# A change to a kernel

A Trainium2 kernel in raw Bass. Each change is traced through the code before it is run; then its result is given, and at the end why.

## The inputs

From the reference program:

~~~python
kernel_name = 'mk_perceiver_d1_seqx_r4_85c551'
~~~

The reference program's inputs, by name, type and shape:

~~~text
x: float32 [64, 32, 256]
ctx_1024: float32 [64, 257, 256]
L0_xattn_Wq: float32 [256, 256]
L0_xattn_bq: float32 [256]
L0_xattn_Wk: float32 [256, 256]
L0_xattn_bk: float32 [256]
L0_xattn_Wv: float32 [256, 256]
L0_xattn_bv: float32 [256]
L0_attn_Wq: float32 [256, 256]
L0_attn_bq: float32 [256]
L0_attn_Wk: float32 [256, 256]
L0_attn_bk: float32 [256]
L0_attn_Wv: float32 [256, 256]
L0_attn_bv: float32 [256]
L0_attn_Wo: float32 [256, 256]
L0_attn_bo: float32 [256]
L0_ffn_gate_W: float32 [256, 8]
L0_ffn_W1: float32 [8, 256, 512]
L0_ffn_b1: float32 [8, 512]
L0_ffn_W2: float32 [8, 512, 256]
L0_ffn_b2: float32 [8, 256]
~~~

## The kernel

This version passes the check below. Parts that the changes do not touch are left out, as marked.

~~~python
from contextlib import ExitStack
import numpy as np
import concourse.bass as bass
from concourse import mybir
ALU = mybir.AluOpType
ACT = mybir.ActivationFunctionType
AX = mybir.AxisListType
F32 = mybir.dt.float32
BF16 = mybir.dt.bfloat16
I32 = mybir.dt.int32
U32 = mybir.dt.uint32
P = 128
B, T, D = 64, 32, 256
S = 257
H, DH = 16, 16
E, HID = 8, 512
N = B * T
GB = P // T
G = N // P
DC = D // P
SK = (S - 1) // P
HC = P // DH
HQ = P // T
TOP = 2
TILES = (N * TOP - E) // P + E
LOOK = 8
# ... lines 27 to 32 stand in the diff
LN_EPS = 1e-5
MASKED = -1e30
C_IDENT = 0
# ... lines 36 to 41 left out
C_TOKEN = C_FIRST + E
C_TILE = C_TOKEN + TOP * 2
C_FULL = C_TILE + TABLE
C_EARLIER = C_FULL + N // P
C_UP_TO = C_EARLIER + P
C_END = C_UP_TO + E * E
# ... lines 48 to 68 left out
    slots = np.zeros((SLOTS, 3), np.int32)
# ... lines 70 to 72 left out
class Group:
    def __init__(self, i, c):
        self.i, self.c, self.p = i, c, c % 2
    def count(self, before=0):
        return self.i * 2 + (self.c + 1 - before)
    def visits(self):
        return self.i + (self.c // 2 + 1)
    def index(self):
        return self.i * 2 + self.c
class Tile:
    def __init__(self, i, c):
        self.i, self.c, self.pair, self.ring, self.slot = i, c, c % 2, c % RING, c % LOOK
    def index(self):
        return self.i * LOOK + self.c
    def count(self, before=0):
        return self.i * LOOK + (self.c + 1 - before)
# ... lines 89 to 92 left out
    def pair_visits(self, before=0):
        return self.i * (LOOK // 2) + (self.c // 2 + 1 - before)
    def ahead(self, n):
# ... lines 96 to 104 stand in the diff
            step(t, *(t.ahead(k) for k in (1, 2, RING)))
    for n in range(whole * LOOK, TILES):
        t = Tile(n // LOOK, n % LOOK)
        step(t, *(t.ahead(k) if n + k < TILES else None for k in (1, 2, RING)))
def wait(engine, semaphore, value):
    if not (isinstance(value, int) and value <= 0):
        engine.wait_ge(semaphore, value)
# ... lines 112 to 128 stand in the diff
        engine.sem_inc(passed, 1)
def perceiver_layer(nc, x, ctx, consts, slots_init, xWq, xbq, xWk, xbk, xWvT, xbv, WqT, bq, WkT, bk, WvT, bv, WoT, bo,
# ... lines 131 to 133 left out
    with ExitStack() as stack:
        slots = nc.dram_tensor("slots", (SLOTS, 3), I32, kind="Internal").ap()
        choice_rows = nc.dram_tensor("choice_rows", (TOP * N + SLOTS, D), F32, kind="Internal").ap()
        normed_rows = nc.dram_tensor("normed_rows", (N + P, D), F32, kind="Internal").ap()
        def sb(name, shape, dt=F32):
            return stack.enter_context(nc.sbuf_tensor(name, shape, dt))
        def ps(name, shape=(P, 512), dt=F32):
            return stack.enter_context(nc.psum_tensor(name, list(shape), dt))
        def sem(name):
            return stack.enter_context(nc.semaphore(name))
        cst = sb("cst", [P, C_END])
        ident = cst[:, C_IDENT:C_IDENT + P]
# ... lines 146 to 167 left out
        ctx_in = sb("ctx_in", [P, 2, GB, SK, D])
# ... lines 169 to 194 left out
        k_heads = sb("k_heads", [P, DC, GB, HC * T])
# ... lines 196 to 214 left out
        top_gates = sb("top_gates", [P, 8])
        top_experts = sb("top_experts", [P, 8], U32)
        top_expert = sb("top_expert", [P, TOP])
        top_sum = sb("top_sum", [P, 2])
        chosen = sb("chosen", [P, TOP, E])
        routed = sb("routed", [P, E], BF16)
        routed_before = sb("routed_before", [P, 2, E], BF16)
        earlier = sb("earlier", [P, P], BF16)
        ones = sb("ones", [P, P], BF16)
# ... lines 224 to 238 stand in the diff
        tile_row = sb("tile_row", [1, 2, TABLE])
        table = sb("table", [1, 2, TABLE], I32)
# ... lines 241 to 247 stand in the diff
        widths = (RING * D, 2 * D, 2 * D, 2 * HID, 2 * HID)
        xg, xgT, exp_out, hid, hid_relu = (reused[:, sum(widths[:n]):sum(widths[:n + 1])] for n in range(len(widths)))
        xg = xg.rearrange("p (t d) -> p t d", t=RING)
        xgT = xgT.rearrange("p (t c n) -> p t c n", t=2, c=DC)
        exp_out = exp_out.rearrange("p (t d) -> p t d", t=2)
        hid = hid.rearrange("p (t c n) -> p t c n", t=2, c=HID // P)
        hid_relu = hid_relu.rearrange("p (t c n) -> p t c n", t=2, c=HID // P)
        exp_scaled = sb("exp_scaled", [P, 2, D])
        choices = w1[:].rearrange("p e c n -> p (e c n)").rearrange("p (k g d) -> p k g d", k=TOP, g=G)
        turn = [ps("turn0"), ps("turn1")]
        xa = [ps("xa0"), ps("xa1")]
# ... lines 259 to 264 stand in the diff
        out_stored = sem("out_stored")
        ones_set, power_set, fused, fused_copied, fused_bias, bias_copied = (
            sem(n) for n in ("ones_set", "power_set", "fused", "fused_copied", "fused_bias", "bias_copied"))
        names = ("stats1 mv1 eps1 rstd1 xn1 xn1T_ps xn1T_ready x_bv_ready qbk0 qbk_ready qkT_ps qkT_ready "
# ... lines 269 to 272 left out
                 "att_scale_ready attT_ps attT_ready y_ps y_ready yT_ps yT_ready o_ps x2_ready "
                 "stats3 mv3 eps3 rstd3 xn3_ready x3_ready "
# ... lines 275 to 286 stand in the diff
        choice_loaded = [sem(f"choice_loaded{n}") for n in range(COMBINE)]
        dve_passed, pool_passed, pe_passed = sem("dve_passed"), sem("pool_passed"), sem("pe_passed")
        s = {n: sem(n) for n in names.split()}
# ... lines 290 to 292 left out
        def load_choice(engine, k, q):
            rows = choice_rows[k * N + q * GC * P:k * N + (q + 1) * GC * P]
            engine.dma_start(choices[:, k, q * GC:(q + 1) * GC], rows.rearrange("(g p) d -> p g d", p=P)).then_inc(choice_loaded[q], 16)
        @block.sync
        def _(sp):
# ... lines 298 to 336 left out
            def load_expert(a):
                src, w, weights_in = (W1, w1, w1_in) if a.p == 0 else (W2, w2, w2_in)
                e = bass.ds(a.i + a.c // 2, 1)
                sp.dma_start(w[:, e].rearrange("p e c n -> p (e c) n"), src[e].rearrange("e (c p) n -> p (e c) n", p=P)).then_inc(weights_in, 16)
                if a.p == 1:
                    sp.dma_start(b2_rows[:, e].rearrange("p e n -> p (e n)"), b2[e].broadcast_to([P, D])).then_inc(exp_b_in, 16)
            def slot(a, b, d, c, f):
                run((store, d))
                if a is not None and not (isinstance(a.i, int) and a.index() + 2 >= G):
# ... lines 346 to 361 stand in the diff
                    sp.wait_ge(scattered_out[t.pair], t.pair_visits() * 16)
                    load_ids(t.ahead(LOOK), first_slot(t.ahead(LOOK)))
            for n in range(TILES, TABLE):
                sp.wait_ge(ids_loaded[n % LOOK], 16 * (TABLE // LOOK))
            for n in (TILES - 2, TILES - 1):
                sp.wait_ge(scattered_out[n % 2], Tile(0, n).pair_visits() * 16)
# ... lines 368 to 375 left out
        def _(pool):
# ... lines 377 to 384 left out
            def rstd_of(g, n):
                pool.wait_ge(s[f"mv{n}"], g.count())
                nc.gpsimd.tensor_tensor(var_eps[:, n - 1], mean_var[:, n - 1, 1:2], eps[:], ALU.add).then_inc(s[f"eps{n}"], 1)
                pool.wait_ge(s[f"eps{n}"], g.count())
                nc.gpsimd.tensor_tensor(rstd[:, n - 1], var_eps[:, n - 1], power[:], ALU.pow).then_inc(s[f"rstd{n}"], 1)
# ... lines 390 to 408 left out
            def residual3(d):
                pool.wait_ge(s["xn3_ready"], d.count())
                nc.gpsimd.tensor_tensor(x3[:, bass.ds(d.index(), 1)], x2[:, d.p].unsqueeze(1), xn3[:, d.p].unsqueeze(1), ALU.add).then_inc(s["x3_ready"], 1)
            def scatter(c):
                if isinstance(c.i, int) and c.index() == 0:
                    pool.wait_ge(slots_empty, 16)
                pool.wait_ge(s["row_ready"], c.count())
# ... lines 416 to 445 stand in the diff
            act.wait_ge(fused, 1)
            nc.scalar.activation(wqk[:], xa[0][:].rearrange("p (c d) -> p c d", c=DC), ACT.Copy, scale=SCALE).then_inc(fused_copied, 1)
            def copy_out(dst, bank, cols, ready, done, g):
                act.wait_ge(s[ready], g.count())
                nc.scalar.copy(dst, bank[:, 0:cols]).then_inc(s[done], 1)
# ... lines 451 to 511 left out
            def slot(a, b, d, c, f):
                run((norm1T, a), (norm3T, c), (self_weightsT, d), (queries, a), (norm2T, b), (gates_exp, c), (self_yT, d),
                    (cross_exp, a), (values, b), (cross_probsT, a), (key_heads, b), (lambda g: turned(g, 0), f),
# ... lines 515 to 523 stand in the diff
            def current_w1(t):
                e = act.value_load(table[0:1, 0, bass.ds(t.index(), 1)], min_val=0, max_val=E - 1)
                wait(act, s["hid_ps"], t.count(2))
# ... lines 527 to 539 stand in the diff
            for q in range(COMBINE):
                load_choice(act, 1, q)
        @block.vector
        def _(dve):
# ... lines 544 to 548 left out
            def mean_of(g, n):
                wait_apart(dve, s[f"stats{n}"], g.count(), dve_passed)
                nc.vector.bn_aggr(mean_var[:, n - 1], stats[:, n - 1]).then_inc(s[f"mv{n}"], 1)
# ... lines 552 to 596 left out
            def weights_sum(c):
# ... lines 598 to 600 left out
                nc.vector.reciprocal(top_sum[:, 1:2], top_sum[:, 0:1]).then_inc(s["top_recip"], 1)
            def chosen_rows(c):
                dve.wait_ge(s["top_expert_ready"], c.count())
                for k in range(TOP):
                    nc.vector.tensor_scalar(chosen[:, k], cst[:, C_EXPERT:C_EXPERT + E], top_expert[:, k:k + 1], None,
                                            ALU.is_equal).then_inc(s["chosen_ready"], 1)
            def routed_rows(c):
# ... lines 608 to 623 stand in the diff
                for k in range(TOP):
                    nc.vector.tensor_tensor_reduce(out=own_place[:, k], in0=chosen[:, k], in1=places[:], scale=1.0, scalar=0.0,
# ... lines 626 to 632 stand in the diff
                    dve.wait_ge(sw_in, 16 * 8)
                dve.wait_ge(s["qk_ps"], b.count())
                rotated(b, sa[0], D, 1, kT, "kT_ready")
                rotated(b, sa[0], 0, 0, qT, "qT_ready")
            def key_heads(b):
# ... lines 638 to 651 left out
            def value_heads(b, n):
                dve.wait_ge(s["vrep_ps"], b.count(1) * 2 + (n + 1))
                nc.vector.tensor_tensor(
                    v_heads[:, 2 * n:2 * n + 2, :, :, 0:DH].rearrange("p b c h w -> p (b c) h w"),
                    sa[1][:].rearrange("p (c h w) -> p c h w", h=HQ, w=DH),
                    vhead_mask.unsqueeze(1).unsqueeze(3).broadcast_to([P, 2 * H // HQ, HQ, DH]), ALU.mult).then_inc(s["v_heads_ready"], 1)
# ... lines 658 to 705 left out
            def slot(a, b, d, c, f):
                run((logits_rows, c), (self_sums, d), (self_scaled, d), (logits_largest, c), (gate_sum_of, c), (gates_of, c),
                    (largest_gates, c), (cross_largest, a), (norm1, f), (cross_bias, a), (largest_experts, c), (weights_sum, c),
                    (chosen_rows, c), (keys_queries, b), (self_end, d), (key_heads, b), (lambda g: value_heads(g, 0), b),
                    (norm3, d), (cross_sum, a), (cross_mix, a), (lambda g: mean_of(g, 1), f), (lambda g: mean_of(g, 3), d),
                    (self_masked, b), (routed_rows, c), (self_largest, b), (lambda g: value_heads(g, 1), b), (slot_rows, c),
# ... lines 712 to 747 stand in the diff
                e = expert_of(t)
                dve.wait_ge(s["hid_ps"], t.count())
                nc.vector.tensor_tensor(hid[:, t.pair].unsqueeze(1), xa[t.pair][:].rearrange("p (e c n) -> p e c n", e=1, c=HID // P),
                                        b1_cols[:, bass.ds(e, 1)].unsqueeze(3).broadcast_to([P, 1, HID // P, P]), ALU.add).then_inc(s["hid_biased"], 1)
# ... lines 752 to 764 stand in the diff
                part = slice(q * GC, (q + 1) * GC)
                dve.wait_ge(choice_loaded[q], 16 * TOP)
                nc.vector.tensor_tensor(choices[:, 0, part], choices[:, 0, part], choices[:, 1, part], ALU.add).then_inc(s["first_added"], 1)
                dve.wait_ge(s["first_added"], q + 1)
                nc.vector.tensor_tensor(x3[:, part], x3[:, part], choices[:, 0, part], ALU.add).then_inc(s["combined"], 1)
        @block.tensor
        def _(pe):
            mm = nc.tensor.matmul
            def transposes(bank, src, n=DC):
                for c in range(n):
                    last = nc.tensor.transpose(bank[:, c * P:(c + 1) * P], src[:, c * P:(c + 1) * P], ident)
                return last
# ... lines 777 to 841 left out
            def logits_rows(c):
# ... lines 843 to 846 left out
                for k in range(DC):
                    last = mm(gp[0:E, 2 * P:3 * P], gate_w[:, k], xn3T[:, k], start=(k == 0), stop=(k == DC - 1))
                last.then_inc(s["logitsT_ps"], 1)
            def logits(c):
                wait_apart(pe, s["logitsT_ready"], c.count(), pe_passed)
                nc.tensor.transpose(gp[:, 3 * P:3 * P + E], logitsT[:], ident[0:E, 0:E]).then_inc(s["logits_ps"], 1)
            def ranks(c):
                wait(pe, s["routed_sum"], c.count(1))
# ... lines 855 to 861 stand in the diff
                for k in range(DC):
                    for j in range(GB):
                        last = mm(xa[0][T * j:T * j + T, 0:S], qkT[:, k, T * j:T * j + T], ctxT[:, a.p, j, k],
                                  start=(k == 0), stop=(k == DC - 1), tile_position=(0, T * j))
                last.then_inc(s["scores"], 1)
            def cross_probsT(a):
# ... lines 868 to 886 left out
            def spread_values(b, n):
                if n == 0:
                    pe.wait_ge(s["vT_ready"], b.count())
                else:
                    pe.wait_ge(s["v_heads_ready"], b.count(1) * 2 + 1)
                for j in range(2):
                    for k in range(DC):
                        last = nc.tensor.transpose(sa[1][:, j * D + k * P:j * D + (k + 1) * P],
                                                   vT[:, k, 2 * n + j].rearrange("p r t -> p (r t)"), ident)
                last.then_inc(s["vrep_ps"], 1)
# ... lines 897 to 922 left out
            def self_out(d):
                pe.wait_ge(s["yT_ready"], d.count())
                for k in range(DC):
                    last = mm(sa[2][:, 0:D], yT[:, k], w_o[:, k], start=(k == 0), stop=(k == DC - 1))
                last.then_inc(s["o_ps"], 1)
            def slot(a, b, d, c, f):
                run((norm1T, a), (norm3T, c), (self_weightsT, d), (queries, a), (logits_rows, c), (self_mix, d), (norm2T, b),
                    (logits, c), (cross_scores, a), (self_yT, d), (projections, b), (self_out, d), (cross_probsT, a),
                    (lambda g: turn_context(g, 0), f), (lambda g: spread_values(g, 0), b), (cross_mix, a), (self_scores, b),
# ... lines 932 to 956 stand in the diff
                if after is not None:
                    turn_rows(after)
# ... lines 959 to 969 stand in the diff
           L0_ffn_gate_W, L0_ffn_W1, L0_ffn_b1, L0_ffn_W2, L0_ffn_b2):
    from concourse import bacc
# ... lines 972 to 991 left out
~~~

## The check

Each version is built for the chip and then run in the instruction-level simulator with its race detector on. The run must end, and the outputs must be finite and agree with the reference within bounds. A version can fail by a data race, a semaphore race, a deadlock, NaN or inf, wrong values, a read of memory that it has not written, or a refusal by the build. The simulator fills memory that was never written with NaN and refuses most reads of bytes that still belong to an earlier tile. The race detector takes semaphore waits and drains, with what follows from them, as order. Queue order serves between TensorE's matmuls and transposes, except in the row-tile case below; on another engine it does not order a compute instruction's write after an earlier compute instruction's read, whatever the distance. It also counts as data races, when nothing orders them, two engines on one PSUM bank and 32-partition quadrant, reads included; two matmuls from different row tiles of one tiling mode into one bank and quadrant; and two Pool instructions in which different Q7 cores both read or both write the same 16 partitions, the cores being counted from each operand's start partition. A wait on an engine's compute instruction covers its earlier compute instructions. Most reads of SBUF or PSUM bytes last written under another tensor's name are refused, padding included.

## Change 1, to the kernel above

~~~diff
--- before.py
+++ after.py
@@ -27,6 +27,9 @@
 RING = 4
 TABLE = -(-TILES // LOOK) * LOOK
 SLOTS = E * N + TABLE * P
+EARLY = LOOK
+EARLY_GROUPS = 12
+LATE = TABLE - EARLY
 COMBINE = 8
 GC = G // COMBINE
 ROPE_BASE = 10000.0
@@ -96,9 +99,6 @@
         return Tile(self.i, self.c + n)
 def tiles(engine, step):
     whole = (TILES - RING) // LOOK
-    for c in range(LOOK):
-        t = Tile(0, c)
-        step(t, *(t.ahead(k) for k in (1, 2, RING)))
     with engine.Fori(1, whole) as i:
         for c in range(LOOK):
             t = Tile(i, c)
@@ -112,17 +112,20 @@
 def pipeline(engine, slot):
     def groups(i, u, known):
         return [Group(i, u - lag) if not known or 0 <= 2 * i + u - lag < G else None for lag in (0, 1, 2, 3, -1)]
-    for t in range(4):
+    for t in range(6):
         slot(*groups(t // 2, t % 2, True))
-    with engine.Fori(2, G // 2 - 1) as i:
+    with engine.Fori(3, G // 2 - 1) as i:
         for u in range(2):
             slot(*groups(i, u, False))
-    for t in range(G - 2, G + 3):
-        slot(*groups(t // 2, t % 2, True))
+    slot(*groups((G - 2) // 2, (G - 2) % 2, True))
+def group(n):
+    return Group(n // 2, n % 2)
+def early(n):
+    return Tile(0, n)
 def run(*steps):
-    for step, group in steps:
-        if group is not None:
-            step(group)
+    for step, which in steps:
+        if which is not None:
+            step(which)
 def wait_apart(engine, semaphore, value, passed):
     wait(engine, semaphore, value)
     if not isinstance(value, int):
@@ -224,15 +227,18 @@
         places = sb("places", [P, E])
         own_place = sb("own_place", [P, TOP, E])
         place = sb("place", [P, TOP])
-        place_slot = sb("place_slot", [P, TOP], I32)
+        place_slot = sb("place_slot", [P, 2, TOP], I32)
         token = sb("token", [P, TOP, 2])
-        slot_row = sb("slot_row", [P, TOP, 3], I32)
+        slot_row = sb("slot_row", [P, 2, TOP, 3], I32)
         counts = sb("counts", [1, E])
         started = sb("started", [1, E, N // P])
         tile_count = sb("tile_count", [1, E])
         up_to = sb("up_to", [1, E, E])
         tile_end = sb("tile_end", [1, E])
         row_skip = sb("row_skip", [1, E])
+        early_count = sb("early_count", [1, E])
+        early_gain = sb("early_gain", [1, E])
+        tile_start = sb("tile_start", [1, LATE])
         passed = sb("passed", [1, TABLE, E])
         passed_rows = sb("passed_rows", [1, TABLE, E])
         tile_expert = sb("tile_expert", [1, 2, TABLE])
@@ -241,7 +247,7 @@
         w1 = sb("w1", [P, E, DC, HID])
         w2 = sb("w2", [P, E, HID // P, D])
         b1_cols = sb("b1_cols", [P, E, HID // P])
-        w1_now = k_heads[:].rearrange("p c b k -> p (c b k)").rearrange("p (t c n) -> p t c n", t=2, c=DC)
+        w1_now = ctx_in[:, 0].rearrange("p b s d -> p (b s d)").rearrange("p (t c n) -> p t c n", t=2, c=DC)
         b2_rows = sb("b2_rows", [P, E, D])
         ids = sb("ids", [P, LOOK, 3], I32)
         reused = ctxT[:].rearrange("p g b c s -> p (g b c s)")
@@ -259,6 +265,10 @@
         sa = [ps("sa0"), ps("sa1"), ps("sa2")]
         gp = ps("gp")
         exp_bank = [sa[2], gp]
+        def turn_bank(t):
+            return turn[0] if isinstance(t.i, int) and t.index() < EARLY else turn[t.pair]
+        def down_bank(t):
+            return turn[1] if isinstance(t.i, int) and t.index() < EARLY else exp_bank[t.pair]
         consts_in, xw_in, xb_in, sw_in, rows_in = (sem(n) for n in ("consts_in", "xw_in", "xb_in", "sw_in", "rows_in"))
         x_loaded = [sem("x_loaded0"), sem("x_loaded1")]
         ctx_loaded = [sem("ctx_loaded0"), sem("ctx_loaded1")]
@@ -275,12 +285,12 @@
                  "xn3T_ps xn3T_ready logitsT_ps logitsT_ready logits_ps logit_bias_ready gate_exp_ready "
                  "gate_recip gates_ready top_gates_ready top_index top_expert_ready chosen_ready routed_ready "
                  "routed_sum rank_ps places_ready place_ready place_slot_ready top_sum_ready top_recip row_ready token_ready "
-                 "counts_ps table_step table_ready "
+                 "table_step table_ready "
                  "xgT_ps xgT_ready w1_ready hid_ps hid_biased hid_ready exp_ps exp_out_ready exp_scaled_ready first_added combined")
         rows_stored = [sem("rows_stored0"), sem("rows_stored1")]
         slots_empty, spare_set, spare_stored, gate_in, w1_in, w2_in, exp_b_in, tri_ready = (
             sem(n) for n in ("slots_empty", "spare_set", "spare_stored", "gate_in", "w1_in", "w2_in", "exp_b_in", "tri_ready"))
-        scattered = sem("scattered")
+        scattered = [sem("scattered0"), sem("scattered1")]
         ids_loaded = [sem(f"ids_loaded{n}") for n in range(LOOK)]
         gathered = [sem(f"gathered{n}") for n in range(RING)]
         scattered_out = [sem("scattered_out0"), sem("scattered_out1")]
@@ -346,16 +356,20 @@
                     load(Group(a.i, a.c + 2))
                 run((load_expert, a))
             pipeline(sp, slot)
-            sp.wait_ge(s["table_ready"], 1)
             def first_slot(t):
                 return sp.value_load(table[0:1, 1, bass.ds(t.index(), 1)], min_val=0, max_val=SLOTS - P)
             def load_ids(t, first):
                 sp.dma_start(ids[:, t.slot], slots[bass.ds(first, P)]).then_inc(ids_loaded[t.slot], 16)
-            first = first_slot(Tile(0, 0))
-            sp.wait_ge(scattered, 16 * TOP * G)
-            load_ids(Tile(0, 0), first)
-            for n in range(1, LOOK):
-                load_ids(Tile(0, n), first_slot(Tile(0, n)))
+            run((store, group(13)), (load_expert, group(15)))
+            sp.wait_ge(s["table_ready"], 1)
+            for sm in scattered:
+                sp.wait_ge(sm, 16 * TOP * EARLY_GROUPS // 2)
+            for n in range(EARLY):
+                load_ids(early(n), first_slot(early(n)))
+            run((store, group(14)), (store, group(15)))
+            sp.wait_ge(s["table_ready"], 2)
+            for sm in scattered:
+                sp.wait_ge(sm, 16 * TOP * G // 2)
             with sp.Fori(0, (TABLE - LOOK) // LOOK) as i:
                 for c in range(LOOK):
                     t = Tile(i, c)
@@ -416,30 +430,49 @@
                 wait_apart(pool, s["place_slot_ready"], c.count(), pool_passed)
                 for k in range(TOP):
                     nc.gpsimd.indirect_dma_start(
-                        out=slots, out_offset=bass.IndirectOffsetOnAxis(ap=place_slot[:, k:k + 1], axis=0),
-                        in_=slot_row[:, k], in_offset=None).then_inc(scattered, 16)
+                        out=slots, out_offset=bass.IndirectOffsetOnAxis(ap=place_slot[:, c.p, k:k + 1], axis=0),
+                        in_=slot_row[:, c.p, k], in_offset=None).then_inc(scattered[c.p], 16)
             def slot(a, b, d, c, f):
                 run((key_heads, b), (lambda g: rstd_of(g, 1), f), (lambda g: rstd_of(g, 3), d), (less_largest, b), (residual3, d),
                     (residual1, f), (lambda g: rstd_of(g, 2), a), (residual2, a), (scatter, c))
             pipeline(pool, slot)
-            for sm in rows_stored:
-                pool.wait_ge(sm, 16 * (G // 2))
-            pool.wait_ge(spare_stored, 16)
             def gather(t):
+                is_early = isinstance(t.i, int) and t.index() < EARLY
+                rows = normed_rows[0:EARLY_GROUPS * P] if is_early else normed_rows
                 wait_apart(pool, ids_loaded[t.slot], t.slot_visits() * 16, pool_passed)
                 nc.gpsimd.indirect_dma_start(
-                    out=xg[:, t.ring], out_offset=None, in_=normed_rows,
+                    out=xg[:, t.ring], out_offset=None, in_=rows,
                     in_offset=bass.IndirectOffsetOnAxis(ap=ids[:, t.slot, 0:1], axis=0)).then_inc(gathered[t.ring], 16)
-            for n in range(RING):
-                gather(Tile(0, n))
-            def step(t, following, after, ahead):
-                if ahead is not None:
-                    pool.wait_ge(s["xgT_ps"], t.count())
-                    gather(ahead)
+            def gather_after(t):
+                pool.wait_ge(s["xgT_ps"], t.count())
+                gather(t.ahead(RING))
+            def scatter_out(t):
                 wait_apart(pool, s["exp_scaled_ready"], t.count(), pool_passed)
                 nc.gpsimd.indirect_dma_start(
                     out=choice_rows, out_offset=bass.IndirectOffsetOnAxis(ap=ids[:, t.slot, 2:3], axis=0),
                     in_=exp_scaled[:, t.pair], in_offset=None).then_inc(scattered_out[t.pair], 16)
+            run((key_heads, group(14)), (lambda g: rstd_of(g, 3), group(13)), (less_largest, group(14)), (residual3, group(13)))
+            for sm in rows_stored:
+                pool.wait_ge(sm, 16 * (EARLY_GROUPS // 2))
+            pool.wait_ge(spare_stored, 16)
+            pool.wait_ge(s["scores"], G - 1)
+            for n in range(RING):
+                gather(early(n))
+            run((lambda g: rstd_of(g, 2), group(15)), (residual2, group(15)), (scatter, group(12)))
+            run((key_heads, group(15)), (lambda g: rstd_of(g, 3), group(14)), (less_largest, group(15)), (residual3, group(14)),
+                (gather_after, early(0)), (scatter, group(13)), (scatter_out, early(0)), (gather_after, early(1)))
+            run((lambda g: rstd_of(g, 3), group(15)), (residual3, group(15)), (scatter_out, early(1)), (gather_after, early(2)),
+                (scatter, group(14)))
+            run((scatter_out, early(2)), (gather_after, early(3)), (scatter, group(15)), (scatter_out, early(3)),
+                (scatter_out, early(4)), (scatter_out, early(5)))
+            for sm in rows_stored:
+                pool.wait_ge(sm, 16 * (G // 2))
+            run((gather_after, early(4)), (gather_after, early(5)), (scatter_out, early(6)), (gather_after, early(6)),
+                (scatter_out, early(7)), (gather_after, early(7)))
+            def step(t, following, after, ahead):
+                if ahead is not None:
+                    gather_after(t)
+                scatter_out(t)
             tiles(pool, step)
         @block.scalar
         def _(act):
@@ -515,9 +548,11 @@
                     (lambda g: turned(g, 1), f), (cross_mixT, a), (lambda g: turned(g, 2), f), (lambda g: turned(g, 3), f),
                     (self_exp, b), (turned_last, f))
             pipeline(act, slot)
-            def step(t, following, after, ahead):
+            def relu(t):
                 act.wait_ge(s["hid_biased"], t.count())
                 nc.scalar.activation(hid_relu[:, t.pair], hid[:, t.pair], ACT.Relu).then_inc(s["hid_ready"], 1)
+            def step(t, following, after, ahead):
+                relu(t)
                 if after is not None:
                     current_w1(after)
                     expert_xT(after)
@@ -527,13 +562,23 @@
                 nc.scalar.copy(w1_now[:, t.pair].unsqueeze(1), w1[:, bass.ds(e, 1)]).then_inc(s["w1_ready"], 1)
             def expert_xT(t):
                 act.wait_ge(s["xgT_ps"], t.count())
-                nc.scalar.copy(xgT[:, t.pair], turn[t.pair][:, 0:D].rearrange("p (c t) -> p c t", c=DC)).then_inc(s["xgT_ready"], 1)
+                nc.scalar.copy(xgT[:, t.pair], turn_bank(t)[:, 0:D].rearrange("p (c t) -> p c t", c=DC)).then_inc(s["xgT_ready"], 1)
+            run((norm1T, group(15)), (norm3T, group(12)), (self_weightsT, group(13)), (queries, group(15)), (norm2T, group(14)),
+                (gates_exp, group(12)), (self_yT, group(13)), (cross_exp, group(15)), (values, group(14)), (cross_probsT, group(15)),
+                (key_heads, group(14)), (cross_mixT, group(15)), (self_exp, group(14)))
             act.wait_ge(w1_in, E * 16)
             act.wait_ge(s["table_ready"], 1)
-            current_w1(Tile(0, 0))
-            current_w1(Tile(0, 1))
-            expert_xT(Tile(0, 0))
-            expert_xT(Tile(0, 1))
+            run((current_w1, early(0)), (expert_xT, early(0)), (current_w1, early(1)), (expert_xT, early(1)))
+            run((norm3T, group(13)), (self_weightsT, group(14)), (norm2T, group(15)), (gates_exp, group(13)), (self_yT, group(14)),
+                (relu, early(0)), (values, group(15)), (key_heads, group(15)), (current_w1, early(2)), (expert_xT, early(2)),
+                (self_exp, group(15)), (relu, early(1)), (current_w1, early(3)), (expert_xT, early(3)))
+            run((norm3T, group(14)), (self_weightsT, group(15)), (gates_exp, group(14)), (self_yT, group(15)),
+                (relu, early(2)), (current_w1, early(4)), (expert_xT, early(4)))
+            run((norm3T, group(15)), (relu, early(3)), (current_w1, early(5)), (gates_exp, group(15)), (expert_xT, early(5)),
+                (relu, early(4)), (current_w1, early(6)), (expert_xT, early(6)), (relu, early(5)), (current_w1, early(7)),
+                (expert_xT, early(7)), (relu, early(6)))
+            act.wait_ge(s["table_ready"], 2)
+            run((current_w1, early(8)), (relu, early(7)), (expert_xT, early(8)), (current_w1, early(9)), (expert_xT, early(9)))
             tiles(act, step)
             for n in (TILES - 2, TILES - 1):
                 act.wait_ge(scattered_out[n % 2], Tile(0, n).pair_visits() * 16)
@@ -608,16 +653,20 @@
                 dve.wait_ge(s["chosen_ready"], c.count() * TOP)
                 nc.vector.tensor_tensor(routed[:], chosen[:, 0], chosen[:, 1], ALU.add).then_inc(s["routed_ready"], 1)
             def slot_rows(c):
-                wait(dve, scattered, c.count(1) * (16 * TOP))
+                wait(dve, scattered[c.p], (c.visits() - 1) * (16 * TOP))
                 dve.wait_ge(s["top_recip"], c.count())
-                nc.vector.tensor_scalar(slot_row[:, :, 1].bitcast(F32), top_gates[:, 0:TOP], top_sum[:, 1:2], None, ALU.mult)
-                nc.vector.tensor_copy(slot_row[:, :, 0:3:2], token[:]).then_inc(s["row_ready"], 1)
+                nc.vector.tensor_scalar(slot_row[:, c.p, :, 1].bitcast(F32), top_gates[:, 0:TOP], top_sum[:, 1:2], None, ALU.mult)
+                nc.vector.tensor_copy(slot_row[:, c.p, :, 0:3:2], token[:]).then_inc(s["row_ready"], 1)
                 dve.wait_ge(s["routed_ready"], c.count())
                 nc.vector.tensor_tensor(routed_before[:, 1 - c.p], routed_before[:, c.p], routed[:], ALU.add).then_inc(s["routed_sum"], 1)
                 dve.wait_ge(s["row_ready"], c.count())
                 nc.vector.tensor_scalar(token[:], token[:], float(P), None, ALU.add).then_inc(s["token_ready"], 1)
             def gate_places(c):
                 dve.wait_ge(s["rank_ps"], c.count())
+                if isinstance(c.i, int) and c.index() == EARLY_GROUPS - 1:
+                    nc.vector.tensor_scalar(counts[:], gp[0:1, 3 * P + 2 * E:3 * P + 3 * E], 1.0 - P, None, ALU.add).then_inc(s["table_step"], 1)
+                if isinstance(c.i, int) and c.index() == G - 1:
+                    nc.vector.tensor_copy(counts[:], gp[0:1, 3 * P + 2 * E:3 * P + 3 * E]).then_inc(s["table_step"], 1)
                 nc.vector.tensor_tensor(places[:], gp[:, 3 * P + E:3 * P + 2 * E], cst[:, C_FIRST:C_FIRST + E], ALU.add).then_inc(s["places_ready"], 1)
             def own_places(c):
                 dve.wait_ge(s["places_ready"], c.count())
@@ -626,7 +675,7 @@
                                                    op0=ALU.mult, op1=ALU.add, accum_out=place[:, k:k + 1]).then_inc(s["place_ready"], 1)
             def own_slots(c):
                 dve.wait_ge(s["place_ready"], c.count() * TOP)
-                nc.vector.tensor_copy(place_slot[:], place[:]).then_inc(s["place_slot_ready"], 1)
+                nc.vector.tensor_copy(place_slot[:, c.p], place[:]).then_inc(s["place_slot_ready"], 1)
             nc.vector.tensor_copy(token[:], cst[:, C_TOKEN:C_TOKEN + TOP * 2].rearrange("p (k c) -> p k c", k=TOP)).then_inc(s["token_ready"], 1)
             def keys_queries(b):
                 if isinstance(b.i, int) and b.index() == 0:
@@ -712,36 +761,54 @@
                     (gate_places, c), (normed3, d), (normed1, f), (cross_end, a), (norm2, a), (bias_score, f), (bias_score_end, f),
                     (lambda g: mean_of(g, 2), a), (own_places, c), (own_slots, c), (normed2, a))
             pipeline(dve, slot)
-            dve.wait_ge(s["counts_ps"], 1)
-            nc.vector.tensor_copy(counts[:], sa[0][0:1, 0:E]).then_inc(s["table_step"], 1)
-            dve.wait_ge(s["table_step"], 1)
-            nc.vector.tensor_tensor(started[:], counts[:].unsqueeze(2).broadcast_to([1, E, N // P]),
-                                    cst[0:1, C_FULL:C_FULL + N // P].unsqueeze(1).broadcast_to([1, E, N // P]),
-                                    ALU.is_gt).then_inc(s["table_step"], 1)
-            dve.wait_ge(s["table_step"], 2)
-            nc.vector.tensor_reduce(tile_count[:], started[:], AX.X, ALU.add).then_inc(s["table_step"], 1)
-            dve.wait_ge(s["table_step"], 3)
-            nc.vector.tensor_tensor(up_to[:], tile_count[:].unsqueeze(1).broadcast_to([1, E, E]),
-                                    cst[0:1, C_UP_TO:C_UP_TO + E * E].rearrange("p (a b) -> p a b", a=E), ALU.mult).then_inc(s["table_step"], 1)
-            dve.wait_ge(s["table_step"], 4)
-            nc.vector.tensor_reduce(tile_end[:], up_to[:], AX.X, ALU.add).then_inc(s["table_step"], 1)
-            nc.vector.tensor_scalar(row_skip[:], tile_count[:], -float(P), float(N), ALU.mult, ALU.add).then_inc(s["table_step"], 1)
-            dve.wait_ge(s["table_step"], 5)
-            tile_number = cst[0:1, C_TILE:C_TILE + TABLE]
-            nc.vector.tensor_tensor(passed[:], tile_number.unsqueeze(2).broadcast_to([1, TABLE, E]),
-                                    tile_end[:].unsqueeze(1).broadcast_to([1, TABLE, E]), ALU.is_ge).then_inc(s["table_step"], 1)
-            dve.wait_ge(s["table_step"], 7)
-            nc.vector.tensor_tensor(passed_rows[:], passed[:], row_skip[:].unsqueeze(1).broadcast_to([1, TABLE, E]),
-                                    ALU.mult).then_inc(s["table_step"], 1)
-            nc.vector.tensor_reduce(tile_expert[:, 0], passed[:], AX.X, ALU.add).then_inc(s["table_step"], 1)
-            dve.wait_ge(s["table_step"], 8)
-            nc.vector.tensor_reduce(tile_row[:, 0], passed_rows[:], AX.X, ALU.add).then_inc(s["table_step"], 1)
-            dve.wait_ge(s["table_step"], 10)
-            nc.vector.tensor_scalar(table[:, 0], tile_expert[:, 0], float(E - 1), None, ALU.min)
-            nc.vector.scalar_tensor_tensor(out=table[:, 1], in0=tile_number, scalar=float(P), in1=tile_row[:, 0],
-                                           op0=ALU.mult, op1=ALU.add).then_inc(s["table_ready"], 1)
-            dve.wait_ge(s["table_ready"], 1)
-            dve.wait_ge(exp_b_in, (E + HID // P) * 16)
+            tile_number = cst[0:1, C_TILE:C_TILE + LATE]
+            def tiles_of_experts(done):
+                dve.wait_ge(s["table_step"], done + 1)
+                nc.vector.tensor_tensor(started[:], counts[:].unsqueeze(2).broadcast_to([1, E, N // P]),
+                                        cst[0:1, C_FULL:C_FULL + N // P].unsqueeze(1).broadcast_to([1, E, N // P]),
+                                        ALU.is_gt).then_inc(s["table_step"], 1)
+                dve.wait_ge(s["table_step"], done + 2)
+                nc.vector.tensor_reduce(tile_count[:], started[:], AX.X, ALU.add).then_inc(s["table_step"], 1)
+                dve.wait_ge(s["table_step"], done + 3)
+                nc.vector.tensor_tensor(up_to[:], tile_count[:].unsqueeze(1).broadcast_to([1, E, E]),
+                                        cst[0:1, C_UP_TO:C_UP_TO + E * E].rearrange("p (a b) -> p a b", a=E), ALU.mult).then_inc(s["table_step"], 1)
+                nc.vector.tensor_scalar(row_skip[:], tile_count[:], -float(P), float(N), ALU.mult, ALU.add).then_inc(s["table_step"], 1)
+                dve.wait_ge(s["table_step"], done + 4)
+                nc.vector.tensor_reduce(tile_end[:], up_to[:], AX.X, ALU.add).then_inc(s["table_step"], 1)
+                dve.wait_ge(s["table_step"], done + 6)
+                return done + 6
+            def tiles_passed(done, n):
+                nc.vector.tensor_tensor(passed[:, 0:n], tile_number[:, 0:n].unsqueeze(2).broadcast_to([1, n, E]),
+                                        tile_end[:].unsqueeze(1).broadcast_to([1, n, E]), ALU.is_ge).then_inc(s["table_step"], 1)
+                dve.wait_ge(s["table_step"], done + 1)
+                nc.vector.tensor_tensor(passed_rows[:, 0:n], passed[:, 0:n], row_skip[:].unsqueeze(1).broadcast_to([1, n, E]),
+                                        ALU.mult).then_inc(s["table_step"], 1)
+                nc.vector.tensor_reduce(tile_expert[:, 0, 0:n], passed[:, 0:n], AX.X, ALU.add).then_inc(s["table_step"], 1)
+                dve.wait_ge(s["table_step"], done + 2)
+                nc.vector.tensor_reduce(tile_row[:, 0, 0:n], passed_rows[:, 0:n], AX.X, ALU.add).then_inc(s["table_step"], 1)
+                dve.wait_ge(s["table_step"], done + 4)
+                return done + 4
+            def early_table():
+                done = tiles_passed(tiles_of_experts(0), EARLY)
+                nc.vector.tensor_scalar(table[:, 0, 0:EARLY], tile_expert[:, 0, 0:EARLY], float(E - 1), None, ALU.min)
+                nc.vector.scalar_tensor_tensor(out=table[:, 1, 0:EARLY], in0=tile_number[:, 0:EARLY], scalar=float(P), in1=tile_row[:, 0, 0:EARLY],
+                                               op0=ALU.mult, op1=ALU.add).then_inc(s["table_ready"], 1)
+                nc.vector.tensor_scalar(early_count[:], tile_end[:], float(EARLY), None, ALU.min).then_inc(s["table_step"], 1)
+                dve.wait_ge(s["table_step"], done + 1)
+                nc.vector.tensor_scalar(early_gain[:], early_count[:], -1.0, early_count[:, E - 1:E], ALU.mult, ALU.add).then_inc(s["table_step"], 1)
+                nc.vector.tensor_scalar(tile_start[:], tile_number, early_count[:, 0:1], float(P), ALU.add, ALU.mult).then_inc(s["table_step"], 1)
+                dve.wait_ge(s["table_step"], done + 2)
+                nc.vector.tensor_tensor(early_gain[:, 0:E - 1], early_count[:, 1:E], early_count[:, 0:E - 1], ALU.subtract).then_inc(s["table_step"], 1)
+            EARLY_STEPS = 14
+            def late_table():
+                done = tiles_of_experts(EARLY_STEPS)
+                nc.vector.tensor_tensor(tile_end[:], tile_end[:], early_count[:], ALU.subtract).then_inc(s["table_step"], 1)
+                nc.vector.scalar_tensor_tensor(out=row_skip[:], in0=early_gain[:], scalar=float(P), in1=row_skip[:],
+                                               op0=ALU.mult, op1=ALU.add).then_inc(s["table_step"], 1)
+                dve.wait_ge(s["table_step"], done + 2)
+                tiles_passed(done + 2, LATE)
+                nc.vector.tensor_scalar(table[:, 0, EARLY:TABLE], tile_expert[:, 0, 0:LATE], float(E - 1), None, ALU.min)
+                nc.vector.tensor_tensor(table[:, 1, EARLY:TABLE], tile_start[:], tile_row[:, 0, 0:LATE], ALU.add).then_inc(s["table_ready"], 1)
             def expert_of(t):
                 return dve.value_load(table[0:1, 0, bass.ds(t.index(), 1)], min_val=0, max_val=E - 1)
             def hidden(t):
@@ -752,13 +819,49 @@
             def step(t, following, after, ahead):
                 if following is not None:
                     hidden(following)
+                expert_out(t)
+            def expert_out(t):
                 e = expert_of(t)
                 dve.wait_ge(s["exp_ps"], t.count())
-                nc.vector.tensor_tensor(exp_out[:, t.pair].unsqueeze(1), exp_bank[t.pair][:, 0:D].unsqueeze(1), b2_rows[:, bass.ds(e, 1)], ALU.add).then_inc(s["exp_out_ready"], 1)
+                nc.vector.tensor_tensor(exp_out[:, t.pair].unsqueeze(1), down_bank(t)[:, 0:D].unsqueeze(1), b2_rows[:, bass.ds(e, 1)], ALU.add).then_inc(s["exp_out_ready"], 1)
                 dve.wait_ge(s["exp_out_ready"], t.count())
                 wait(dve, scattered_out[t.pair], t.pair_visits(1) * 16)
                 nc.vector.tensor_scalar(exp_scaled[:, t.pair], exp_out[:, t.pair], ids[:, t.slot, 1:2].bitcast(F32), None, ALU.mult).then_inc(s["exp_scaled_ready"], 1)
-            hidden(Tile(0, 0))
+            def first_table(g):
+                early_table()
+                dve.wait_ge(s["table_ready"], 1)
+            def last_table(g):
+                late_table()
+                dve.wait_ge(s["table_ready"], 2)
+            run((logits_rows, group(12)), (self_sums, group(13)), (self_scaled, group(13)), (logits_largest, group(12)),
+                (gate_sum_of, group(12)), (gates_of, group(12)), (largest_gates, group(12)), (cross_largest, group(15)),
+                (cross_bias, group(15)), (largest_experts, group(12)), (weights_sum, group(12)), (chosen_rows, group(12)),
+                (first_table, group(15)), (keys_queries, group(14)), (self_end, group(13)), (key_heads, group(14)),
+                (lambda g: value_heads(g, 0), group(14)), (norm3, group(13)), (cross_sum, group(15)), (cross_mix, group(15)),
+                (lambda g: mean_of(g, 3), group(13)), (self_masked, group(14)), (routed_rows, group(12)), (self_largest, group(14)),
+                (lambda g: value_heads(g, 1), group(14)), (slot_rows, group(12)), (gate_places, group(12)), (normed3, group(13)),
+                (cross_end, group(15)), (norm2, group(15)), (lambda g: mean_of(g, 2), group(15)), (own_places, group(12)),
+                (own_slots, group(12)), (normed2, group(15)))
+            dve.wait_ge(exp_b_in, (E + HID // P) * 16)
+            run((logits_rows, group(13)), (self_sums, group(14)), (self_scaled, group(14)), (logits_largest, group(13)),
+                (gate_sum_of, group(13)), (gates_of, group(13)), (largest_gates, group(13)), (largest_experts, group(13)),
+                (weights_sum, group(13)), (chosen_rows, group(13)), (hidden, early(0)), (keys_queries, group(15)),
+                (self_end, group(14)), (key_heads, group(15)), (lambda g: value_heads(g, 0), group(15)), (norm3, group(14)),
+                (lambda g: mean_of(g, 3), group(14)), (self_masked, group(15)), (routed_rows, group(13)), (self_largest, group(15)),
+                (lambda g: value_heads(g, 1), group(15)), (hidden, early(1)), (slot_rows, group(13)), (gate_places, group(13)),
+                (normed3, group(14)), (expert_out, early(0)), (own_places, group(13)), (own_slots, group(13)))
+            run((logits_rows, group(14)), (self_sums, group(15)), (self_scaled, group(15)), (logits_largest, group(14)),
+                (gate_sum_of, group(14)), (gates_of, group(14)), (largest_gates, group(14)), (hidden, early(2)),
+                (largest_experts, group(14)), (weights_sum, group(14)), (chosen_rows, group(14)), (expert_out, early(1)),
+                (self_end, group(15)), (norm3, group(15)), (lambda g: mean_of(g, 3), group(15)), (routed_rows, group(14)),
+                (slot_rows, group(14)), (normed3, group(15)), (gate_places, group(14)), (own_places, group(14)),
+                (own_slots, group(14)), (hidden, early(3)))
+            run((expert_out, early(2)), (logits_rows, group(15)), (logits_largest, group(15)), (gate_sum_of, group(15)),
+                (gates_of, group(15)), (largest_gates, group(15)), (largest_experts, group(15)), (weights_sum, group(15)),
+                (chosen_rows, group(15)), (routed_rows, group(15)), (hidden, early(4)), (slot_rows, group(15)),
+                (gate_places, group(15)), (own_places, group(15)), (own_slots, group(15)), (expert_out, early(3)),
+                (hidden, early(5)), (last_table, group(15)), (expert_out, early(4)), (hidden, early(6)), (expert_out, early(5)),
+                (hidden, early(7)), (expert_out, early(6)), (expert_out, early(7)), (hidden, early(8)))
             tiles(dve, step)
             dve.wait_ge(s["x3_ready"], G)
             for q in range(COMBINE):
@@ -855,7 +958,12 @@
                 pe.wait_ge(s["routed_ready"], c.count())
                 rank = gp[:, 3 * P + E:3 * P + 2 * E]
                 mm(rank, earlier[:], routed[:], start=True, stop=False)
-                mm(rank, ones[:], routed_before[:, c.p], start=False, stop=True).then_inc(s["rank_ps"], 1)
+                last = mm(rank, ones[:], routed_before[:, c.p], start=False, stop=True)
+                if isinstance(c.i, int) and c.index() in (EARLY_GROUPS - 1, G - 1):
+                    so_far = gp[0:1, 3 * P + 2 * E:3 * P + 3 * E]
+                    mm(so_far, ones[:, 0:1], routed[:], start=True, stop=False)
+                    last = mm(so_far, ones[:, 0:1], routed_before[:, c.p], start=False, stop=True)
+                last.then_inc(s["rank_ps"], 1)
             def cross_scores(a):
                 pe.wait_ge(s["qkT_ready"], a.count())
                 pe.wait_ge(s["ctxT_ready"], a.count() * 5)
@@ -932,25 +1040,38 @@
                     (lambda g: turn_context(g, 1), f), (cross_mixT, a), (lambda g: spread_values(g, 1), b),
                     (lambda g: turn_context(g, 2), f), (lambda g: turn_context(g, 3), f), (ranks, c), (cross_out, a), (turn_last, f))
             pipeline(pe, slot)
-            pe.wait_ge(s["routed_sum"], G)
-            mm(sa[0][0:1, 0:E], ones[:, 0:1], routed_before[:, G % 2], start=True, stop=True).then_inc(s["counts_ps"], 1)
-            pe.wait_ge(w2_in, E * 16)
-            pe.wait_ge(s["table_ready"], 1)
             def expert_of(t):
                 return pe.value_load(table[0:1, 0, bass.ds(t.index(), 1)], min_val=0, max_val=E - 1)
-            for _ in range(25):
-                nc.tensor.transpose(turn[1][:, 0:P], ident, ident)
             def turn_rows(t):
                 pe.wait_ge(gathered[t.ring], t.ring_visits() * 16)
-                transposes(turn[t.pair], xg[:, t.ring]).then_inc(s["xgT_ps"], 1)
-            def up(t):
-                pe.wait_ge(s["w1_ready"], t.count())
-                pe.wait_ge(s["xgT_ready"], t.count())
-                for m in range(HID // P):
+                transposes(turn_bank(t), xg[:, t.ring]).then_inc(s["xgT_ps"], 1)
+            def up_half(t, half):
+                for m in range(half * 2, half * 2 + 2):
                     for k in range(DC):
                         last = mm(xa[t.pair][:, m * P:(m + 1) * P], w1_now[:, t.pair, k, m * P:(m + 1) * P], xgT[:, t.pair, k],
                                   start=(k == 0), stop=(k == DC - 1))
-                last.then_inc(s["hid_ps"], 1)
+                return last
+            def up_first(t):
+                pe.wait_ge(s["w1_ready"], t.count())
+                pe.wait_ge(s["xgT_ready"], t.count())
+                up_half(t, 0)
+            def up_rest(t):
+                up_half(t, 1).then_inc(s["hid_ps"], 1)
+            def up(t):
+                up_first(t)
+                up_rest(t)
+            def down_half(t, half):
+                e = expert_of(t)
+                for k in range(half * 2, half * 2 + 2):
+                    last = mm(down_bank(t)[:, 0:D].unsqueeze(1), hid_relu[:, t.pair, k], w2[:, bass.ds(e, 1), k], start=(k == 0), stop=(k == HID // P - 1))
+                return last
+            def down_first(t):
+                if t.index() > 0:
+                    pe.wait_ge(s["exp_out_ready"], t.count(1))
+                pe.wait_ge(s["hid_ready"], t.count())
+                down_half(t, 0)
+            def down_rest(t):
+                down_half(t, 1).then_inc(s["exp_ps"], 1)
             def step(t, following, after, ahead):
                 if following is not None:
                     up(following)
@@ -959,11 +1080,36 @@
                 e = expert_of(t)
                 pe.wait_ge(s["hid_ready"], t.count())
                 for k in range(HID // P):
-                    last = mm(exp_bank[t.pair][:, 0:D].unsqueeze(1), hid_relu[:, t.pair, k], w2[:, bass.ds(e, 1), k], start=(k == 0), stop=(k == HID // P - 1))
+                    last = mm(down_bank(t)[:, 0:D].unsqueeze(1), hid_relu[:, t.pair, k], w2[:, bass.ds(e, 1), k], start=(k == 0), stop=(k == HID // P - 1))
                 last.then_inc(s["exp_ps"], 1)
-            turn_rows(Tile(0, 0))
-            up(Tile(0, 0))
-            turn_rows(Tile(0, 1))
+            run((norm1T, group(15)), (norm3T, group(12)), (self_weightsT, group(13)), (queries, group(15)), (logits_rows, group(12)),
+                (self_mix, group(13)), (norm2T, group(14)), (logits, group(12)), (cross_scores, group(15)), (self_yT, group(13)),
+                (projections, group(14)), (self_out, group(13)), (cross_probsT, group(15)),
+                (lambda g: spread_values(g, 0), group(14)), (cross_mix, group(15)), (self_scores, group(14)),
+                (cross_mixT, group(15)), (lambda g: spread_values(g, 1), group(14)), (ranks, group(12)), (cross_out, group(15)),
+                (turn_rows, early(0)))
+            pe.wait_ge(s["xgT_ready"], 1)
+            run((turn_rows, early(1)),)
+            run((norm3T, group(13)), (self_weightsT, group(14)), (logits_rows, group(13)), (self_mix, group(14)), (up, early(0)),
+                (norm2T, group(15)), (logits, group(13)), (self_yT, group(14)), (projections, group(15)), (self_out, group(14)),
+                (up, early(1)), (turn_rows, early(2)), (lambda g: spread_values(g, 0), group(15)), (self_scores, group(15)),
+                (lambda g: spread_values(g, 1), group(15)), (ranks, group(13)))
+            pe.wait_ge(w2_in, E * 16)
+            pe.wait_ge(s["table_ready"], 1)
+            run((down_first, early(0)), (down_rest, early(0)), (up, early(2)), (turn_rows, early(3)))
+            run((norm3T, group(14)), (self_weightsT, group(15)), (logits_rows, group(14)), (self_mix, group(15)), (logits, group(14)),
+                (down_first, early(1)), (self_yT, group(15)), (down_rest, early(1)), (self_out, group(15)), (up, early(3)),
+                (ranks, group(14)), (turn_rows, early(4)), (down_first, early(2)))
+            run((norm3T, group(15)), (down_rest, early(2)), (logits_rows, group(15)), (up_first, early(4)), (logits, group(15)),
+                (up_rest, early(4)), (turn_rows, early(5)), (down_first, early(3)), (down_rest, early(3)), (ranks, group(15)),
+                (up, early(5)), (turn_rows, early(6)), (down_first, early(4)), (down_rest, early(4)),
+                (up, early(6)), (turn_rows, early(7)), (down_first, early(5)), (down_rest, early(5)),
+                (up, early(7)), (down_first, early(6)), (down_rest, early(6)), (down_first, early(7)), (down_rest, early(7)))
+            pe.wait_ge(s["table_ready"], 2)
+            turn_rows(early(8))
+            up(early(8))
+            pe.wait_ge(s["exp_out_ready"], EARLY)
+            turn_rows(early(9))
             tiles(pe, step)
 def kernel(x, ctx_1024, L0_xattn_Wq, L0_xattn_bq, L0_xattn_Wk, L0_xattn_bk, L0_xattn_Wv, L0_xattn_bv,
            L0_attn_Wq, L0_attn_bq, L0_attn_Wk, L0_attn_bk, L0_attn_Wv, L0_attn_bv, L0_attn_Wo, L0_attn_bo,
~~~

### Trace

1. Hunks in order.
   - Constants: EARLY=8, EARLY_GROUPS=12, LATE=TABLE-8.
   - `tiles` drops its first trip. `pipeline` ends at t=14.
   - `place_slot` and `slot_row` get two halves. New `early_count`, `early_gain`, `tile_start`.
   - `w1_now` moves from `k_heads` to `ctx_in[:, 0]`.
   - `turn_bank` and `down_bank` put early tiles on turn[0] and turn[1].
   - `counts_ps` goes. `scattered` splits by parity.
   - Sync, Pool, Act, DVE and PE get hand-written slots for t=15 to 18, mixed with tiles 0 to 7.
   - The table is built in two parts; `ranks` gains two matmuls into `gp`.

2. Trip counts. N=2048, G=16, TILES=(4096-8)//128+8=39, TABLE=40, LATE=32. `pipeline` runs t=0..5, then `Fori(3, 7)` for t=6..13, then t=14 with a=14, b=13, d=12, c=11, f=15. The hand slots cover (15,14,13,12), then b=15,d=14,c=13, then d=15,c=14, then c=15. Nothing is lost. Group(7,-3) has index 11 and an int `i`, so the early count in `ranks` and `gate_places` fires there. `tiles` starts at tile 8; before it come `turn_rows` 0..9, `up` 0..8, `hidden` 0..8, `expert_xT` 0..9 and gathers 0..11. These match what step(8) expects.

3. `table_step`. Counts make 1; started 2, tile_count 3, up_to 4, row_skip 5, tile_end 6 (waited). passed 7, passed_rows 8, tile_expert 9, tile_row 10 (waited). early_count 11, early_gain 12, tile_start 13, second early_gain 14. EARLY_STEPS=14 agrees; group 15's counts make 15 and the late half waits for 15. The second `early_gain` write waits for 12, so its overlap with the first is ordered.

4. Table values. counts+1-128 > 128k gives full tiles only. 3072 rows over 8 experts leave at least 17 full tiles, so eight early tiles exist, filled by groups 0..11. For late tile j of expert e the sum is (j+ec[0])·128 + eN - 128·te[e-1] + 128·(ec[e]-ec[0]), with te the late cumulative counts after subtraction of early ones. Is that the right slot? The local tile is j-(te-ec)[e-1]+ec[e]-ec[e-1], which is j-te[e-1]+ec[e] with te taken before subtraction, as `row_skip` uses it. It agrees. Past the last expert the gain is 0, and the row stays below SLOTS.

5. `scattered`. Can the wait for 192 on one half be met by group 12's scatter? `slot_rows(12)` first waits `scattered[0]` at (7-1)*32=192, and Pool scatters 12 only after `row_ready`. No mixed count. The same wait precedes `own_slots`, so both halves of `place_slot` are free. For `rows_stored` at 96, the waits around the stores are left out; reuse of `xn3[:, d.p]` calls for an ordered previous store.

6. Early reads of DRAM. `gather` reads `normed_rows[0:1536]`, disjoint from stores 12..15. `load_ids` reads full tiles of `slots` while later groups scatter to other rows. The addresses are disjoint in fact, since ranks only grow.

7. Aliased SBUF. `ctx_in[:, 0]` is 4*2*256=2048 elements, and `w1_now` needs 2*2*512=2048. Its last user is group 14 at t=14; Act has passed t=15's `cross_mixT`, whose PE producer follows. `xg`, `xgT`, `exp_out` fill 2048 columns, within half 0 of `ctxT`; Pool waits `scores` at 15, group 14's. `hid` falls mainly in half 1, and `hidden(0)` waits `hid_ps`, after `cross_scores(15)` on PE. Both aliases keep one tensor name.

8. PSUM early tiles. turn[0]: `turn_rows(1)` waits `xgT_ready` 1; `turn_rows(n+1)` follows `up` of n, which waits `xgT_ready` n+1. turn[1]: `down_first(t)` waits `exp_out_ready` t; `turn_rows(9)` waits 8. xa: `up(2)` follows `down_first(0)`, whose `hid_ready` 1 implies `hid_biased` 1; `up(4)` follows `down_first(2)`. `hid_relu`: `relu(2)` needs `up(2)`, behind `down_rest(0)`. `xgT`: `expert_xT(2)` follows `current_w1(2)` waiting `hid_ps` 1. All close.

9. `up(0)` into xa[0] at t=16: has DVE finished with group 15's cross banks? `cross_mixT(15)` stands before it and uses DVE's `mix` of group 15. Its wait lines are left out.

10. `gp`. At t=17 DVE runs `(normed3, group(15)), (gate_places, group(14))`, the reverse of the pipeline's order. PE at t=18 runs `norm3T(15)`, `down_rest(2)`, `logits_rows(15)`; the last writes `gp[0:E, 2 * P:3 * P]`. What orders that after `gate_places(14)` reading `gp`? `xn3_ready` 16 precedes the read; `down_first(2)` needs `hid_ready` 3 and `exp_out_ready` 2, both earlier. `hidden(3)` follows the read, but PE meets `hid_ready` 4 only at `down_first(3)`. So the order must come from the waits in `norm3T` or in `logits_rows`' unprinted opening lines, where `places_ready` could be waited on. This cannot be settled here. The Trainium skill's PSUM page makes two engines on one bank and quadrant an error, so this is the riskiest place.

11. `so_far` uses columns 400..407 of `gp`, on partition 0. `start=True` clears bits in that bank and quadrant, but the rank group has ended, so no sum is lost.

12. Deadlock. Pool issues gathers 0..3 after `residual3(13)`, which needs `normed3(13)`; that needs `ranks(12)` on PE, ahead of `turn_rows(0)`. Sync needs only `table_ready` 1 and old scatters. Pool at t=16: `scatter(13)` needs `own_slots(13)`, after `expert_out(0)`, which needs `down(0)`, `relu(0)` and `up(0)`; none needs later Pool work. `normed3(14)` and `normed3(15)` need `rstd3`, issued before the blocking Pool waits of their slots. Tile 7's `scatter_out` precedes its ids reload. `expert_out(2)` waits `scattered_out[0]` 16, issued after `scatter(13)`. No cycle appears.

13. Weighing. Counts, table arithmetic, aliases and tile banks close on printed lines. The one open place is `gp` in step 10, a possible data race depending on unprinted waits. The forecast is a pass. The riskiest new access among printed lines is `turn_rows(9)` into turn[1], closed by `pe.wait_ge(s["exp_out_ready"], EARLY)`; the swap in step 10 is the main reservation.

Verdict before the run: it passes the check (chance of passing: 62 in 100).

### Result

The version passed the check. It also gave the right result on a Trainium2 chip.

## Why change 1 passed

A near version failed with a semaphore race:

~~~text
SemaphoreRace: DVE (I-2489) waits for semaphore $126 scattered >= 32, which can be met by Pool (I-647) (incremented it to 16), Pool (I-650) (incremented it to 32) and also by Pool (I-703) (incremented it to 48), Pool (I-706) (incremented it to 64): on hardware the wait may pass after either.
~~~

From that version to this one (the hunks that bear on the fault; 2 others are left out):

~~~diff
--- before.py
+++ after.py
@@ -291,5 +291,5 @@
         slots_empty, spare_set, spare_stored, gate_in, w1_in, w2_in, exp_b_in, tri_ready = (
             sem(n) for n in ("slots_empty", "spare_set", "spare_stored", "gate_in", "w1_in", "w2_in", "exp_b_in", "tri_ready"))
-        scattered = sem("scattered")
+        scattered = [sem("scattered0"), sem("scattered1")]
         ids_loaded = [sem(f"ids_loaded{n}") for n in range(LOOK)]
         gathered = [sem(f"gathered{n}") for n in range(RING)]
@@ -363,10 +363,12 @@
             run((store, group(13)), (load_expert, group(15)))
             sp.wait_ge(s["table_ready"], 1)
-            sp.wait_ge(scattered, 16 * TOP * EARLY_GROUPS)
+            for sm in scattered:
+                sp.wait_ge(sm, 16 * TOP * EARLY_GROUPS // 2)
             for n in range(EARLY):
                 load_ids(early(n), first_slot(early(n)))
             run((store, group(14)), (store, group(15)))
             sp.wait_ge(s["table_ready"], 2)
-            sp.wait_ge(scattered, 16 * TOP * G)
+            for sm in scattered:
+                sp.wait_ge(sm, 16 * TOP * G // 2)
             with sp.Fori(0, (TABLE - LOOK) // LOOK) as i:
                 for c in range(LOOK):
@@ -430,5 +432,5 @@
                     nc.gpsimd.indirect_dma_start(
                         out=slots, out_offset=bass.IndirectOffsetOnAxis(ap=place_slot[:, c.p, k:k + 1], axis=0),
-                        in_=slot_row[:, c.p, k], in_offset=None).then_inc(scattered, 16)
+                        in_=slot_row[:, c.p, k], in_offset=None).then_inc(scattered[c.p], 16)
             def slot(a, b, d, c, f):
                 run((key_heads, b), (lambda g: rstd_of(g, 1), f), (lambda g: rstd_of(g, 3), d), (less_largest, b), (residual3, d),
@@ -650,5 +654,5 @@
                 nc.vector.tensor_tensor(routed[:], chosen[:, 0], chosen[:, 1], ALU.add).then_inc(s["routed_ready"], 1)
             def slot_rows(c):
-                wait(dve, scattered, c.count(2) * (16 * TOP))
+                wait(dve, scattered[c.p], (c.visits() - 1) * (16 * TOP))
                 dve.wait_ge(s["top_recip"], c.count())
                 nc.vector.tensor_scalar(slot_row[:, c.p, :, 1].bitcast(F32), top_gates[:, 0:TOP], top_sum[:, 1:2], None, ALU.mult)
~~~

The easiest break is in `slot_rows`. With two halves of `slot_row` and `place_slot`, group c needs only group c-2's scatters complete, while group c-1's may still be in flight.

The near version, which already had the halves, asked this of one counter: `wait(dve, scattered, c.count(2) * (16 * TOP))`. For group 2 that is >= 32. The message says 32 can be met by I-647 and I-650, and also by I-703 and I-706, which bring the counter to 48 and 64. Those are likely the two scatters of group 0 and of group 1. Group 1's increments could then stand in for group 0's, and a half could be rewritten while a DMA still reads it.

Here `.then_inc(scattered[c.p], 16)` and `(c.visits() - 1) * (16 * TOP)` keep one group in flight per counter: group 2 waits for 32 on `scattered[0]`, which only group 0 can have raised. Group 4 then waits for 64. Sync's first wait becomes 192 on each half; group 12 cannot add early, as its own `slot_rows` waits for 192 first.

The message decides the near run. The skill's DMA page gives the same rule: one semaphore per in-flight slot, since DMAs sharing one can fill each other's count. The kernel before the change used `c.count(1)`, so every earlier scatter had finished.

The trace in hindsight. The forecast was right. Step 5 decided the semaphore question, but it worked only the 192 case and not group 2's wait for 32, where the near version failed. Its sentence that "both halves of `place_slot` are free" is false: group c's wait frees only half `c.p`, while group c-1's scatters may still read the other.

Step 4 is false where it first defines te as "the late cumulative counts after subtraction of early ones"; `row_skip` uses `tile_count`, so it is before subtraction, as that step later says. Step 12 is false in "Sync needs only `table_ready` 1 and old scatters": `(store, group(13))` stands ahead of them.

Steps 5, 7, 9 and 10 leaned on left-out lines. The pass settles, for the simulator, the doubts in 9 and 10 about xa[0] and `gp`; which line orders `gp` remains unprinted. The result on the chip was right too.

To carry over. When a buffer filled or read by DMAs is split into halves so that a wait looks two uses back, check that each half has its own semaphore, so that a later DMA's increments cannot meet the wait for an earlier one.
